# Selective state-space scan block with routed experts over four batches

A Trainium2 kernel in raw Bass, and a series of changes to it. Each change is traced through the code, then its result is given.

The kernel runs four batches of sixteen blocks, each 128 channels by 512 time steps, and splits every block into eight slots of two states. ACT forms decays with `Exp`, DVE multiplies `du` by `Bb` and scans into `h`, Pool multiplies `h` by `Cb` in place, and PE sums the products into `yT`. Pool forms `du_s` for the next block and ACT copies it into `du`. A static `PLAN` places the projections, the layer norms and the previous batch's routing and experts into the same slots, with a tail of 240 slots after the last batch. The engines are ordered only by counting semaphores that start at `1 + start`, with `start` 0 by default, so by default a wait for `1 + k` asks for k increments.

## The inputs

The reference program's inputs, by name, type and shape:

~~~text
x: float32 [4, 1024, 1024]
ctx_1024: float32 [4, 1024, 512]
L0_xattn_in_proj_w: float32 [1024, 512]
L0_xattn_conv_w: float32 [1024, 4]
L0_xattn_conv_b: float32 [1024]
L0_xattn_x_proj_w: float32 [64, 1024]
L0_xattn_dt_proj_w: float32 [1024, 32]
L0_xattn_dt_proj_b: float32 [1024]
L0_xattn_A_log: float32 [1024, 16]
L0_xattn_D: float32 [1024]
L0_ffn_switch_w: float32 [8, 1048576]
L0_ffn_switch_b: float32 [8]
L0_ffn_w1: float32 [8, 64, 64]
L0_ffn_b1: float32 [8, 64]
L0_ffn_w2: float32 [8, 64, 64]
L0_ffn_b2: float32 [8, 64]
L0_ffn_w3: float32 [1024, 1024]
L0_ffn_b3: float32 [1024]
~~~

## The kernel

This version passes the check below. Parts that the changes do not touch are left out, as marked.

~~~python
from contextlib import ExitStack
import concourse.bass as bass
from concourse import mybir
F32 = mybir.dt.float32
U32 = mybir.dt.uint32
ALU = mybir.AluOpType
ACT = mybir.ActivationFunctionType
AX = mybir.AxisListType
P = 128
NB, L, DI, DM = 4, 1024, 1024, 512
T = 512
TH = L // T
TB = T // P
J = DI // P
N = 16
DR = 32
DC = 4
E = 8
HD = 64
DK = DM // P
EPS = 1e-5
PAIRS = N // 2
HL = DC - 1
SD = 128
SWL = DI // SD
QD = 512
NQ = DI // QD
RA = 4
RH = 3
SLOTS = PAIRS
STEPS = TH * J
ALL = NB * STEPS
AHEAD = 10
UR = 10
POOLED = ()
NV = N - len(POOLED)
TAIL = 240
W3C = 4
RING_A, RING_B, RING_T = 8, 3, 19
S, F0, F1, F2, YT, DU, M0, M1 = 0, 1, 2, 3, 4, 5, 6, 7
def conv_slot(st):
    return 2 if st % J == J - 1 else 1
def pooled(n):
    return n % 2 == 1 and n // 2 in POOLED
VEC = [n for n in range(N) if not pooled(n)]
class Schedule:
    def __init__(self):
        self.slots = [[[] for _ in range(STEPS * SLOTS if b < NB else TAIL)] for b in range(NB + 1)]
        rows = []
        for b in range(NB):
# ... lines 51 to 71 left out
    def add(self, b, t, *what):
        self.slots[b][t].append(what)
# ... lines 74 to 217 left out
PLAN = Schedule()
def build(nc, x, ctxT, w_inT, conv_w, conv_b, x_projT, dt_projT, dt_b, A_log, D, sw, sw_b,
          w1T, b1, w2T, b2, w3T, b3, out):
    x1_d = nc.dram_tensor("x1_scratch", (NB, L, DI), F32, kind="Internal").ap()
    bc_d = nc.dram_tensor("bc_scratch", (NB * TH, 2 * N, T), F32, kind="Internal").ap()
    with ExitStack() as ctx:
        def sb(name, shape, dt=F32):
            return ctx.enter_context(nc.sbuf_tensor(name, shape, dt))
        counts = []
        def sem(name, start=0):
            s = ctx.enter_context(nc.semaphore(name))
            counts.append((s, 1 + start))
            return s
        ident = sb("ident", [P, P])
        ones = sb("ones", [P, P])
        diag = sb("diag", [P, 32])
        iota = sb("iota", [P, E])
        minus_half = sb("minus_half", [P, 1])
        xpw = sb("xpw", [P, J, DR + 2 * N])
        dtw = sb("dtw", [P, DI])
        cw = sb("cw", [P, J, DC])
        cb = sb("cb", [P, J])
        Dv = sb("Dv", [P, J])
        Av = sb("Av", [P, J * N])
        b1c = sb("b1c", [P, E])
        b2c = sb("b2c", [P, E])
        b3c = sb("b3c", [P, J])
        swb = sb("swb", [P, E])
        ctxs = sb("ctxs", [P, DK, T])
        win = sb("win", [P, 2, DK, P])
        halo = sb("halo", [P, J, HL])
        cw9 = sb("cw9", [P, J, HL, HL])
        edge9 = sb("edge9", [P, J, HL, HL])
        edge = sb("edge", [P, J, HL])
        u = sb("u", [P, UR, T])
        dtaug = sb("dtaug", [DR + 1, T])
        Bb = sb("Bb", [P, N, T])
        Cb = sb("Cb", [P, N, T])
        delta = sb("delta", [P, 2, T])
        dA = sb("dA", [P, RA, T])
        du_s = sb("du_s", [P, T])
        duB_s = sb("duB_s", [P, 2, T])
# ... lines 260 to 289 left out
        def sw_tiles(a, n):
            flat = a.rearrange("p a b -> p (a b)").rearrange("p (n e d) -> p n e d", n=n, e=E)
            return [flat[:, k] for k in range(n)]
# ... lines 293 to 301 left out
        dense = ctx.enter_context(nc.psum_tensor("dense", [P, 8, T], F32))
# ... lines 303 to 374 left out
        CONSTS = 13
        MASKS = 3
# ... lines 377 to 380 left out
        def turns(slot):
            for b in range(NB + 1):
                for t in range(len(PLAN.slots[b])):
                    slot(b, t)
        def bank_of(b, *name):
            return PLAN.use[(b, *name)][0]
        def count(b, *name):
            return PLAN.use[(b, *name)][1]
        def last_step(b, st, what):
            return count(b, what, st - 1) + 1 if st else count(b - 1, what, STEPS - 1) + 1
        def late(b, t, q):
            return t % SLOTS == q and (t >= SLOTS or b > 0) and (b < NB or t < SLOTS)
        def chunk_block(G):
            return G // STEPS, G // J % TH, G % J
        def vec_index(g, n):
            return NV * g + sum(m < n for m in VEC)
        def pool_index(g, n):
            return len(POOLED) * g + sum(pooled(m) for m in range(n))
        def f_index(b, k):
            return 2 * TB * b + k
        def logit_batch(b, k):
            return b - 1 if k >= TB else b
        def sw_index(b, k, i):
            return SWL * f_index(logit_batch(b, k), k) + i
        def sw_tile(b, k, i):
            m = SWL * (k % TB) + i
            if k < TB:
                return ring_b[m % RING_B], sw_b_loaded[m % RING_B], 1 + 16 * (b * len(range(m % RING_B, SWL * TB, RING_B)) + m // RING_B + 1)
            if b < NB:
                r = m % RING_A
                return ring_a[r], sw_a_loaded[r], 1 + 16 * ((b - 1) * len(range(r, SWL * TB, RING_A)) + m // RING_A + 1)
            return ring_t[m % RING_T], sw_t_loaded[m % RING_T], 1 + 16 * (m // RING_T + 1)
        def ln1_fills(i):
            return sum(what == "ln1" for _, what, _ in PLAN.ring[i % 2:i + 1:2])
        def row_of(b, what, k):
            if (b, what, k) in PLAN.fill:
                i = PLAN.fill[(b, what, k)]
                return row[:, i % 2, :], row_loaded[i % 2], 1 + 16 * (i // 2 + 1)
            i = k - TB - 2 if what == "logits" else 2 + k
            return tail_rows[i], tail_row_loaded[i], 1 + 16
        def turn_index(b, uu, k):
            return 2 * TB * (b - 1) + TB * uu + k
        def half(uu):
            return 1 - uu
        def xT_of(b, uu):
            return xT_tail if b == NB and uu else xT[:]
        def hs_of(b, hp):
            return hs_tail if b == NB and hp % 2 else hs[:]
        def part_index(b, uu, dh, k, c):
            a, z = (dh, uu) if b == NB else (uu, dh)
            return 2 * NQ * TB * W3C * (b - 1) + W3C * (TB * (NQ * a + z) + k) + c
        def w3_of(b, uu, dh, c):
            if b < NB:
                return w3h, w3_loaded[c], 1 + 16 * (2 * NQ * (b - 1) + NQ * uu + dh + 1)
            if dh == 0:
                return w3h, w3_loaded[c], 1 + 16 * (2 * NQ * (b - 1) + 1)
            return w3_tail, w3_tail_loaded[c], 1 + 16
        @block.sync
        def _(sync):
            e = sync
            def load_row(p, src):
                e.dma_start(row[:, p, :], src.rearrange("o p d -> p (o d)")).then_inc(row_loaded[p], 16)
            def load_win(G, j):
                e.dma_start(win[:, G % 2], w_inT[j]) \
                    .then_inc(win_loaded[G % 2], 16)
            def load_ctx(b, th):
                e.dma_start(ctxs[:], ctxT[b:b + 1, :, th * T:(th + 1) * T]
                            .rearrange("o (k p) t -> p (o k) t", p=P)).then_inc(ctx_loaded, 16)
            def load_bc(c, q):
                for i, dst in ((0, Bb), (N, Cb)):
                    e.dma_start(dst[:, 2 * q:2 * q + 2, :], bc_d[c:c + 1, i + 2 * q:i + 2 * q + 2, :]
                                .rearrange("o n t -> (o n) t").partition_broadcast(P)).then_inc(bc_loaded[q], 16)
            def load_xz(b, th, j):
                e.dma_start(xz[:], x[b:b + 1, j * P:(j + 1) * P, th * T:(th + 1) * T]
                            .rearrange("o e t -> (o e) t")).then_inc(xz_loaded, 16)
# ... lines 456 to 458 left out
            with nc.allow_non_contiguous_dma(reason="small weights, once"):
                for dst, src in (
                    (cw[:], conv_w.rearrange("(j p) k -> p j k", p=P)),
                    (cb[:], conv_b.rearrange("(j p) -> p j", p=P)),
                    (xpw[:], x_projT.rearrange("(j p) k -> p j k", p=P)),
                    (Dv[:], D.rearrange("(j p) -> p j", p=P)),
                    (Av[:].rearrange("p (j n) -> p j n", n=N), A_log.rearrange("(j p) n -> p j n", p=P)),
                    (b1c[0:HD], b1.rearrange("e f -> f e")),
                    (b1c[HD:P], b1.rearrange("e f -> f e")),
                    (b2c[0:HD], b2.rearrange("e d -> d e")),
                    (b2c[HD:P], b2.rearrange("e d -> d e")),
                    (swb[:], sw_b.partition_broadcast(P)),
                    (b3c[:], b3.rearrange("(j p) -> p j", p=P)),
                    (dtw[0:DR], dt_projT),
                    (dtw[DR:DR + 1], dt_b),
                ):
                    e.dma_start(dst, src).then_inc(const_loaded, 16)
            for G in range(2, AHEAD + 1):
                if G <= J and G >= 1:
                    k = G - 2
                    if k >= 2:
                        e.wait_ge(row_free[k % 2], 1 + k // 2)
                    load_row(k % 2, x[0:1, k * P:(k + 1) * P, :])
                e.wait_ge(xin_done, 1 + G)
                load_win(G, G % J)
# ... lines 484 to 488 left out
            e.wait_ge(bc_stored, 1 + 16)
            for q in range(PAIRS):
                load_bc(0, q)
            load_xz(0, 0, 0)
# ... lines 493 to 495 left out
            def row_unused(i):
                b, what, k = PLAN.ring[i - 2]
                if what == "ln1":
                    e.wait_ge(row_free[i % 2], 1 + ln1_fills(i - 2))
                if what == "logits":
                    e.wait_ge(sw_used, 1 + sw_index(b, k, SWL - 1) + 1)
                    if k >= TB:
                        e.wait_ge(tr_done, 1 + 2 * turn_index(b, 0, k - TB) + 2)
                if what == "turn":
                    e.wait_ge(tr_done, 1 + 2 * turn_index(b, 1, k) + 2)
            def load_x1(dst, done, b, k):
                e.wait_ge(x1_stored, 1 + 16 * (STEPS * (b + 1) if k >= TB else STEPS * b + J))
                e.dma_start(dst, x1_d[b:b + 1, k * P:(k + 1) * P, :].rearrange("o p d -> p (o d)")).then_inc(done, 16)
            def reload_bc(g, c, q):
                if q == 0:
                    e.wait_ge(bc_stored, 1 + 16 * (c + 1))
                e.wait_ge(duB_done, 1 + vec_index(g, 2 * q + 2))
                e.wait_ge(duB_s_done, 1 + pool_index(g, 2 * q + 2))
                e.wait_ge(prod_done, 1 + 1 + PAIRS * g + q + 1)
                load_bc(c, q)
            def slot(b, t):
                st, q = divmod(t, SLOTS)
                g, c = STEPS * b + st, TH * b + st // J
                if late(b, t, 4):
                    e.wait_ge(x1_done, 1 + g)
                    bo, th, j = chunk_block(g - 1)
                    e.dma_start(x1_d[bo:bo + 1, th * T:(th + 1) * T, j * P:(j + 1) * P]
                                .rearrange("o (k p) e -> p (o k) e", p=P), xt[:]).then_inc(x1_stored, 16)
                if b < NB:
                    th, j = divmod(st, J)
                    if q == 5 and g + AHEAD + 1 < ALL:
                        e.wait_ge(xin_done, 1 + g + AHEAD + 1)
                        load_win(g + AHEAD + 1, (g + AHEAD + 1) % J)
# ... lines 529 to 536 left out
                    if q == 6:
                        e.wait_ge(x1_stored, 1 + 16 * g)
                        e.dma_start(xt[:], x[b:b + 1, th * T:(th + 1) * T, j * P:(j + 1) * P]
                                    .rearrange("o (k p) e -> p (o k) e", p=P)).then_inc(xt_loaded, 16)
                    if q == 7 and g + 1 < ALL:
                        e.wait_ge(zT_done, 1 + g + 1)
                        load_xz(*chunk_block(g + 1))
# ... lines 544 to 546 left out
                for what, *a in PLAN.slots[b][t]:
                    if what == "row_load":
                        i = PLAN.fill[(b, *a)]
                        row_unused(i)
                        k = a[1]
                        if a[0] == "ln1":
                            load_row(i % 2, x[b + 1:b + 2, k * P:(k + 1) * P, :])
                        else:
                            load_x1(row[:, i % 2, :], row_loaded[i % 2], logit_batch(b, k) if a[0] == "logits" else b - 1, k)
                    elif what == "tail_row":
                        k = a[0]
                        if k >= 2:
                            e.wait_ge(duB_done, 1 + vec_index(ALL - 1, 2 * (k - 1)))
                            e.wait_ge(duB_s_done, 1 + pool_index(ALL - 1, 2 * (k - 1)))
                        load_x1(tail_rows[k], tail_row_loaded[k], NB - 1, TB + 2 + k if k < 2 else k - 2)
                    elif what == "sw_load":
                        k, i = a
                        m = SWL * (k % TB) + i
                        ring = RING_B if k < TB else RING_A if b < NB else RING_T
                        if m >= ring:
                            e.wait_ge(sw_used, 1 + sw_index(b, k, i) - ring + 1)
                        elif k < TB:
                            if b:
                                e.wait_ge(sel_step, 1 + 9 * b)
                        elif m < RING_B:
                            e.wait_ge(sw_used, 1 + sw_index(b, TB, 0))
                        elif b < NB and m == RING_B:
                            e.wait_ge(o_done, 1 + 2 * J * (b - 1))
                        elif b < NB or m < RING_B + 4:
                            e.wait_ge(part_done, 1 + part_index(b, 0, 0, 0, 0))
                        elif m < RING_B + 4 + PAIRS:
                            e.wait_ge(prod_done, 1 + 1 + PAIRS * (ALL - 1) + m - RING_B - 4 + 1)
                        else:
                            n = N // 2 + 2 * (m - RING_B - 4 - PAIRS + 1)
                            e.wait_ge(duB_done, 1 + vec_index(ALL - 1, n))
                            e.wait_ge(duB_s_done, 1 + pool_index(ALL - 1, n))
                        dst, done, _ = sw_tile(b, k, i)
                        e.dma_start(dst, sw[k * P:(k + 1) * P, i]).then_inc(done, 16)
                    elif what == "experts":
                        if b < NB:
# ... lines 587 to 620 left out
        def _(pool):
            e = pool
            e.memset(ident[:], 0.0).then_inc(ident_step, 1)
            e.wait_ge(ident_step, 2)
            e.affine_select(out=ident[:], in_=ident[:], compare_op=ALU.not_equal, fill=1.0, base=0,
                            pattern=[[-1, P]], channel_multiplier=1).then_inc(ident_step, 1)
            e.wait_ge(masks, 1 + MASKS)
            def ln1_rstd(b):
                e.wait_ge(ln1_step, 1 + 3 * J * (b + 1))
                e.wait_ge(zn_done, 1 + STEPS * b)
                e.tensor_tensor(r1[:], mv1[:, :, 1], minus_half[:, 0:1].broadcast_to([P, J]), ALU.pow).then_inc(ln1_rs, 1)
            e.wait_ge(const_loaded, 1 + 16 * CONSTS)
            e.memset(cw9[:], 0.0).then_inc(edge_step, 1)
# ... lines 634 to 637 left out
            def edges(b):
# ... lines 639 to 648 left out
                e.tensor_tensor(edge[:], edge[:], cb[:].unsqueeze(2).broadcast_to([P, J, HL]), ALU.add) \
                    .then_inc(edge_done, 1)
            def du_of(g, delta_ready):
                e.wait_ge(evac[S], delta_ready)
                e.wait_ge(du_done, 1 + g)
                e.tensor_tensor(du_s[:], delta[:, g % 2, :], u[:, g % UR, :], ALU.mult).then_inc(du_s_done, 1)
                e.wait_ge(du_s_done, 1 + g + 1)
            def times_b(g, q):
                n, i = 2 * q + 1, pool_index(g, 2 * q + 1)
                if g % J == 0:
                    e.wait_ge(bc_loaded[q], 1 + 32 * (g // J + 1))
                if i >= 2:
                    e.wait_ge(h_done, 1 + scan_of_pooled(i - 2) + 1)
                e.tensor_tensor(duB_s[:, i % 2, :], du_s[:], Bb[:, n, :], ALU.mult).then_inc(duB_s_done, 1)
            def scan_of_pooled(i):
                g, k = divmod(i, len(POOLED))
                return N * g + 2 * POOLED[k] + 1
# ... lines 666 to 668 left out
            for q in (0, 1):
                if q in POOLED:
                    times_b(0, q)
            def slot(b, t):
                st, q = divmod(t, SLOTS)
                g, c = STEPS * b + st, TH * b + st // J
                if late(b, t, 3):
                    e.wait_ge(xt_loaded, 1 + 16 * g)
                    e.wait_ge(yg_done, 1 + g)
                    e.tensor_tensor(xt[:], szT[:], xt[:], ALU.add).then_inc(x1_done, 1)
                if b < NB:
                    th, j = divmod(st, J)
                    s = 2 * (q % RH)
                    e.wait_ge(h_done, 1 + N * g + 2 * q + 2)
                    if th == 0:
                        e.tensor_copy(state[:, j * N + 2 * q:j * N + 2 * q + 2], h[:, s:s + 2, T - 1]) \
                            .then_inc(saved, 1)
                    if j == 0:
                        e.wait_ge(bc_loaded[q], 1 + 32 * (c + 1))
                    if th == 0:
                        e.wait_ge(saved, 1 + PAIRS * (J * b + j) + q + 1)
                    e.tensor_tensor(h[:, s:s + 2, :], h[:, s:s + 2, :], Cb[:, 2 * q:2 * q + 2, :],
                                    ALU.mult).then_inc(prod_done, 1)
                    if q == 4 and g + 1 < ALL:
                        du_of(g + 1, 1 + count(b, "v", st) + 1)
                    ahead = divmod(PAIRS * g + q + 2, PAIRS)
                    if ahead[0] < ALL and ahead[1] in POOLED:
                        times_b(*ahead)
                    if st == STEPS - 2 and q == 4 and b + 1 < NB:
                        edges(b + 1)
                for what, *a in PLAN.slots[b][t]:
                    if what == "rstd":
                        k = a[0]
                        f = f_index(logit_batch(b, k), k)
                        e.wait_ge(mv_step, 1 + 5 * f + 5)
                        p = logit_batch(b, k) % 2
                        if logit_batch(b, k) >= 2:
                            e.wait_ge(renorm_done, 1 + TB * (logit_batch(b, k) - 1))
                        e.tensor_tensor(r2[:, p, k:k + 1], mv[:, 1:2], minus_half[:, 0:1], ALU.pow).then_inc(rs_done, 1)
                        e.wait_ge(rs_done, 1 + f + 1)
                        e.tensor_tensor(nm2[:, p, k:k + 1], mv[:, 2:3], r2[:, p, k:k + 1], ALU.mult).then_inc(nm_done, 1)
                    elif what == "ln1_rstd":
                        ln1_rstd(b + 1)
            turns(slot)
        @block.tensor
        def _(pe):
            e = pe
            def in_proj(loads, par, bank, wait):
                e.wait_ge(win_loaded[par], 1 + 16 * loads)
                e.wait_ge(evac[bank], 1 + wait)
                for k in range(DK):
                    mm = e.matmul(dense[:, bank, :], win[:, par, k, :], ctxs[:, k, :],
                                  start=(k == 0), stop=(k == DK - 1))
                mm.then_inc(xin_done, 1)
            def x_proj(c, th, wait):
                e.wait_ge(u_done, 1 + J * (c + 1))
                e.wait_ge(evac[S], 1 + wait)
                x_proj_part(c, range(J // 2))
            def x_proj_part(c, blocks):
                for k in blocks:
                    mm = e.matmul(dense[0:DR + 2 * N, S, :], xpw[:, k, :], u[:, (J * c + k) % UR, :],
                                  start=(k == 0), stop=(k == J - 1))
                    if k == J - 1:
                        mm.then_inc(xdbl_done, 1)
            def before_softplus(c, j, wait):
                e.wait_ge(dtrows_done, 1 + c + 1)
                e.wait_ge(evac[S], 1 + wait)
                e.matmul(dense[:, S, :], dtw[0:DR + 1, j * P:(j + 1) * P], dtaug[:], start=True, stop=True) \
                    .then_inc(v_done, 1)
            def sum_pair(g, q):
                e.wait_ge(prod_done, 1 + 1 + PAIRS * g + q + 1)
                for i in (0, 1):
                    for k in range(TB):
                        mm = e.matmul(yT[:, k, :], h[:, 2 * (q % RH) + i, k * P:(k + 1) * P], ident[:],
                                      is_transpose=True, start=False, stop=(q == PAIRS - 1 and i == 1),
                                      skip_group_check=True)
                mm.then_inc(prod_summed, 1)
# ... lines 746 to 757 left out
            def slot(b, t):
# ... lines 759 to 761 left out
                for what, *a in PLAN.slots[b][t]:
# ... lines 763 to 783 left out
                    elif what == "hidden":
# ... lines 785 to 790 left out
                        for i in (0, 1):
                            bank = bank_of(b, *name, i)
                            e.wait_ge(evac[bank], 1 + count(b, *name, i))
                            e.matmul(dense[:, bank, :], w1s[HD * i:HD * i + HD].rearrange("p k f -> p (k f)"),
                                     xT_of(b, uu)[HD * i:HD * i + HD, hp, :], start=True, stop=True).then_inc(hid_done, 1)
                    elif what == "expert_out":
                        uu, hp = a
# ... lines 798 to 806 left out
                    elif what == "in_proj":
                        G = STEPS * b + a[0] + AHEAD
# ... lines 809 to 836 left out
                for what, *a in PLAN.slots[b][t]:
# ... lines 838 to 851 left out
                                          weights[:, :, 32 * n:32 * n + 32],
                                          start=first, stop=(k % TB == TB - 1 and i == SWL - 1))
                        mm.then_inc(sw_used, 1)
                    elif what == "tile":
                        uu, dh, k, part = a
                        bank = bank_of(b, "tile", uu, dh, k)
                        w3, loaded, value = w3_of(b, uu, dh, part)
                        if part == 0:
                            if dh == 0 and k == 0:
                                last = ("expert_out", uu, J - 1)
                                e.wait_ge(evac[bank_of(b, *last)], 1 + count(b, *last) + 1)
                            e.wait_ge(evac[bank], 1 + count(b, "tile", uu, dh, k))
                            for n in range(QD // P):
                                column = QD // P * dh + n
                                e.matmul(dense[:, bank, n * P:(n + 1) * P], b3c[:, column:column + 1].broadcast_to([P, P]),
                                         ident[:], is_transpose=True, start=(n == 0), stop=False, skip_group_check=True)
                        e.wait_ge(loaded, value)
                        for d in range(J // W3C * part, J // W3C * (part + 1)):
                            mm = e.matmul(dense[:, bank, :], xT_of(b, uu)[:, d, k * P:(k + 1) * P], w3[:, d, :],
                                          start=False, stop=(d == J - 1), skip_group_check=True)
                        mm.then_inc(part_done, 1)
            turns(slot)
        @block.scalar
        def _(act):
            e = act
            e.wait_ge(const_loaded, 1 + 16 * CONSTS)
            e.activation(Av[:], Av[:], ACT.Exp).then_inc(a_ready, 1)
            def tap_one(G, bank, batch, th, j):
                e.wait_ge(xin_done, 1 + 1 + G + 1)
                e.wait_ge(u_done, 1 + G)
                if th == 0:
                    e.wait_ge(edge_done, 1 + batch)
                    e.copy(halo[:, j, :], dense[:, bank, T - HL:T]).then_inc(halo_done, 1)
                    e.activation(u[:, G % UR, :], dense[:, bank, :], ACT.Identity, scale=cw[:, j, HL:DC],
                                 bias=cb[:, j:j + 1]).then_inc(first_tap, 1)
                else:
                    if j == 0:
                        e.wait_ge(edge_done, 1 + batch + 1)
                    for i in range(HL):
                        a = e.activation(u[:, G % UR, i:i + 1], dense[:, bank, i:i + 1], ACT.Identity,
                                         scale=cw[:, j, HL:DC], bias=edge[:, j, i:i + 1])
                    a.then_inc(col_done, 1)
                    e.activation(u[:, G % UR, HL:T], dense[:, bank, HL:T], ACT.Identity, scale=cw[:, j, HL:DC],
                                 bias=cb[:, j:j + 1]).then_inc(first_tap, 1)
            def silu_u(G, bank, evacs):
                e.wait_ge(evac[bank], 1 + evacs)
                e.activation(u[:, G % UR, :], u[:, G % UR, :], ACT.Silu).then_inc(u_done, 1)
            def split_rows(c):
                e.wait_ge(xdbl_done, 1 + c + 1)
                e.wait_ge(bc_stored, 1 + 16 * c)
                e.copy(dtaug[0:DR], dense[0:DR, S, :]).then_inc(dtrows_done, 1)
                e.copy(bcs, dense[DR:DR + 2 * N, S, :]).then_inc(evac[S], 1)
            def softplus_a(g, p):
                e.wait_ge(v_done, 1 + g + 1)
                e.activation(delta[:, p, :], dense[:, S, :], ACT.Abs).then_inc(sp_step, 1)
                e.wait_ge(sp_step, 1 + 3 * g + 1)
                e.activation(delta[:, p, :], delta[:, p, :], ACT.Exp, scale=-1.0).then_inc(sp_step, 1)
            def softplus_b(g, p):
                e.wait_ge(sp_step, 1 + 3 * g + 2)
                e.activation(delta[:, p, :], delta[:, p, :], ACT.Ln, bias=1.0).then_inc(sp_step, 1)
            def copy_du(g):
                e.wait_ge(du_s_done, 1 + g + 1)
                e.wait_ge(duB_done, 1 + NV * g)
                e.copy(du[:], du_s[:]).then_inc(du_done, 1)
            def exp_ln_table():
                e.preload_act_table_set("natural_log_exp_and_others")
# ... lines 918 to 926 left out
            softplus_b(0, 0)
            copy_du(0)
            e.wait_ge(a_ready, 3)
            def slot(b, t):
                st, q = divmod(t, SLOTS)
                g, c = STEPS * b + st, TH * b + st // J
                G = g - 1 + AHEAD
                if b < NB and late(b, t, 0) and st % J == J - 1 and c + 1 < NB * TH:
                    split_rows(c + 1)
                if b < NB and late(b, t, conv_slot(st)) and G < ALL:
                    e.wait_ge(du_s_done, 1 + g)
                    tap_one(G, S, *chunk_block(G))
                if b < NB:
                    th, j = divmod(st, J)
                    if q == 0:
                        e.wait_ge(prod_summed, 1 + PAIRS * g + 1)
                        e.activation(uD[:], u[:, g % UR, :], ACT.Copy, scale=Dv[:, j:j + 1]).then_inc(uD_done, 1)
                        e.wait_ge(evac[S], 1 + (last_step(b, st, "v") if g else AHEAD // 2 + 2))
                    for n in (2 * q, 2 * q + 1):
                        if pooled(n):
                            e.wait_ge(h_done, 1 + max(N * g + n - 1, 0))
                            dst = dense[:, M1, :]
                        else:
                            i = vec_index(g, n)
                            if i >= RA:
                                e.wait_ge(h_done, 1 + N * ((i - RA) // NV) + VEC[(i - RA) % NV] + 1)
                            dst = dA[:, i % RA, :]
                        e.activation(dst, delta[:, st % 2, :], ACT.Exp,
                                     scale=Av[:, j * N + n:j * N + n + 1]).then_inc(dA_done, 1)
                    if q == 3:
                        if st == 0:
                            e.wait_ge(ln1_done, 1 + b + 1)
                        e.wait_ge(xz_loaded, 1 + 16 * (g + 1))
                        e.activation(xz[:], xz[:], ACT.Identity, scale=r1[:, j:j + 1], bias=nm1[:, j:j + 1]) \
                            .then_inc(zn_done, 1)
                    if q == SLOTS - 1 and g + 1 < ALL:
                        copy_du(g + 1)
                    if q == 4 and g + 1 < ALL:
                        e.wait_ge(du_s_done, 1 + g)
                        softplus_a(g + 1, (st + 1) % 2)
                        softplus_b(g + 1, (st + 1) % 2)
                    if q == 6:
                        e.wait_ge(x1_done, 1 + g)
                        if g and G < ALL:
                            silu_u(G, S, last_step(b, st, "in_proj"))
                        e.wait_ge(zT_done, 1 + g + 1)
                        e.activation(szT[:].rearrange("p k e -> p (k e)"), dense[:, S, :], ACT.Silu) \
                            .then_inc(evac[S], 1)
                        exp_ln_table()
                for what, *a in PLAN.slots[b][t]:
                    if what == "norm":
# ... lines 978 to 983 left out
                    elif what == "pexp":
                        e.wait_ge(route_step, 1 + 5 * (b - 1) + 2)
                        e.activation(rt[:, 1, :], rt[:, 0, :], ACT.Exp, bias=rt[:, 6, 0:1],
                                     accum_out=rt[:, 6, 1:2]).then_inc(pexp_done, 1)
                    elif what == "renorm":
# ... lines 989 to 1018 left out
        def _(dve):
            e = dve
            e.memset(ones[:], 1.0).then_inc(masks, 1)
            e.memset(minus_half[:, 0:1], -0.5).then_inc(masks, 1)
            e.memset(dtaug[DR:DR + 1], 1.0).then_inc(masks, 1)
# ... lines 1024 to 1026 left out
            e.wait_ge(set_up, 1 + E)
            e.tensor_copy(diag[:], ident[:, 0:32]).then_inc(set_up, 1)
            for i in range(1, 4):
                e.wait_ge(set_up, 1 + E + i)
                e.tensor_tensor(diag[:], diag[:], ident[:, 32 * i:32 * i + 32], ALU.add).then_inc(set_up, 1)
            e.wait_ge(a_ready, 2)
            e.tensor_scalar(Av[:], Av[:], -1.0, None, ALU.mult).then_inc(a_ready, 1)
            def tap(G, k, j, bank):
                n = DC - 2 - k
                e.wait_ge(conv_step, 1 + 2 * G + n)
                s = HL - k
                i = e.scalar_tensor_tensor(out=u[:, G % UR, s:T], in0=dense[:, bank, 0:T - s], scalar=cw[:, j, k:k + 1],
                                           in1=u[:, G % UR, s:T], op0=ALU.mult, op1=ALU.add)
                if k:
                    i.then_inc(conv_step, 1)
                else:
                    i.then_inc(evac[bank], 1)
            def ln1_stats(b, k, fill):
                p = fill % 2
                n = 3 * J * b + 3 * k
                e.wait_ge(row_loaded[p], 1 + 16 * (fill // 2 + 1))
                e.bn_stats(bst[:, 0, :], row[:, p, 0:T]).then_inc(ln1_step, 1)
                e.bn_stats(bst[:, 1, :], row[:, p, T:DI]).then_inc(row_free[p], 1)
                e.wait_ge(ln1_step, 1 + n + 1)
                e.wait_ge(row_free[p], 1 + ln1_fills(fill))
                e.bn_aggr(mv1[:, k, :], bst[:].rearrange("p a b -> p (a b)")).then_inc(ln1_step, 1)
                e.wait_ge(ln1_step, 1 + n + 2)
                e.tensor_scalar(mv1[:, k, 1:2], mv1[:, k, 1:2], EPS, None, ALU.add).then_inc(ln1_step, 1)
                e.wait_ge(ln1_step, 1 + n + 3)
            def ln1_shift(b):
                e.wait_ge(ln1_rs, 1 + b + 1)
                e.scalar_tensor_tensor(out=nm1[:], in0=mv1[:, :, 0], scalar=-1.0, in1=r1[:], op0=ALU.mult,
                                       op1=ALU.mult).then_inc(ln1_done, 1)
                e.wait_ge(ln1_done, 1 + b + 1)
            def softplus_c(g, p, waits):
                e.wait_ge(sp_step, 1 + 3 * g + 3)
                e.scalar_tensor_tensor(out=delta[:, p, :], in0=dense[:, S, :], scalar=0.0, in1=delta[:, p, :],
                                       op0=ALU.max, op1=ALU.add).then_inc(evac[S], 1)
                e.wait_ge(evac[S], 1 + waits + 1)
            for G in range(AHEAD):
# ... lines 1067 to 1073 left out
            def slot(b, t):
# ... lines 1075 to 1077 left out
                if late(b, t, 2):
                    e.wait_ge(evac[S], 1 + last_step(b, st, "zT"))
                    e.wait_ge(prod_summed, 1 + PAIRS + PAIRS * g)
                    e.tensor_tensor(szT[:], yT[:], szT[:], ALU.mult).then_inc(yg_done, 1)
                for what, *a in PLAN.slots[b][t]:
                    if what == "stats":
# ... lines 1084 to 1093 left out
                        e.tensor_scalar(mv[:, 1:2], mv[:, 1:2], EPS, None, ALU.add).then_inc(mv_step, 1)
                        e.tensor_scalar(mv[:, 2:3], mv[:, 0:1], -1.0, None, ALU.mult).then_inc(mv_step, 1)
                    elif what == "diagonal":
                        grp = a[0]
# ... lines 1098 to 1118 left out
                        bank = bank_of(b, "tile", uu, dh, k)
                        n = part_index(b, uu, dh, k, 0) // W3C
                        e.wait_ge(part_done, 1 + part_index(b, uu, dh, k, W3C - 1) + 1)
                        e.wait_ge(res_loaded[n % 2], 1 + 16 * (n // 2 + 1))
                        e.tensor_tensor(res[:, n % 2], dense[:, bank, :], res[:, n % 2], ALU.add) \
                            .then_inc(evac[bank], 1)
                    elif what == "ln1_stats":
                        ln1_stats(b + 1, a[0], PLAN.fill[(b, "ln1", a[0])])
                    elif what == "ln1_shift":
                        ln1_shift(b + 1)
                if b == NB:
                    return
                def times_b(g, n):
                    e.wait_ge(du_done, 1 + g + 1)
                    if N * g + n >= 2:
                        e.wait_ge(h_done, 1 + N * g + n - 1)
                    e.tensor_tensor(duB[:, n % 2, :], du[:], Bb[:, n, :], ALU.mult).then_inc(duB_done, 1)
                if g == 0 and q == 0:
                    e.wait_ge(bc_loaded[0], 1 + 32)
                    for n in (0, 1):
                        if n in VEC:
                            times_b(0, n)
                G, jc = g - 1 + AHEAD, (g - 1 + AHEAD) % J
                conv = late(b, t, conv_slot(st)) and G < ALL
                if conv:
                    e.wait_ge(first_tap, 1 + G + 1)
                    tap(G, 2, jc, S)
                for n in (2 * q, 2 * q + 1):
                    if pooled(n):
                        i = pool_index(g, n)
                        e.wait_ge(duB_s_done, 1 + i + 1)
                        decay, inflow = dense[:, M1, :], duB_s[:, i % 2, :]
                    else:
                        e.wait_ge(duB_done, 1 + vec_index(g, n) + 1)
                        decay, inflow = dA[:, vec_index(g, n) % RA, :], duB[:, n % 2, :]
                    e.wait_ge(dA_done, 1 + N * g + n + 1)
                    if n % 2 == 0:
                        e.wait_ge(prod_summed, 1 + PAIRS + PAIRS * g + (q - RH + 1 if q >= RH else min(q - 1, 0)))
                    if th:
                        e.wait_ge(saved, 1 + PAIRS * (J * (b + 1)))
                    e.tensor_tensor_scan(h[:, 2 * (q % RH) + n % 2, :], decay, inflow,
                                         state[:, j * N + n:j * N + n + 1] if th else 0.0, ALU.mult, ALU.add) \
                        .then_inc(h_done, 1)
                    if conv:
                        tap(G, 1 - n % 2, jc, S)
# ... lines 1164 to 1177 left out
            def route1(b, before):
                r = 5 * (b - 1)
                e.wait_ge(lg_done, 1 + b)
                e.tensor_tensor(rt[:, 0, :], dense[:, F0, 0:E], swb[:], ALU.add).then_inc(evac[F0], 1)
                e.wait_ge(evac[F0], 1 + before + 1)
                e.max(rt[:, 4, :], rt[:, 0, :]).then_inc(route_step, 1)
                e.wait_ge(route_step, 1 + r + 1)
                e.tensor_scalar(rt[:, 6, 0:1], rt[:, 4, 0:1], -1.0, None, ALU.mult).then_inc(route_step, 1)
            def route2(b):
                r, n = 5 * (b - 1), 9 * (b - 1)
                e.wait_ge(pexp_done, 1 + b)
                e.reciprocal(rt[:, 6, 2:3], rt[:, 6, 1:2]).then_inc(route_step, 1)
                e.wait_ge(route_step, 1 + r + 3)
                e.tensor_scalar(rt[:, 2, :], rt[:, 1, :], rt[:, 6, 2:3], None, ALU.mult).then_inc(route_step, 1)
                e.wait_ge(route_step, 1 + r + 4)
                e.max(rt[:, 3, :], rt[:, 2, :]).then_inc(route_step, 1)
                e.wait_ge(route_step, 1 + r + 5)
                e.max_index(idx[:], rt[:, 3, :], rt[:, 2, :]).then_inc(top_step, 1)
# ... lines 1196 to 1198 left out
                for i in (0, 1):
# ... lines 1200 to 1203 left out
                    e.tensor_scalar(hot[lo:lo + HD, 3, :], iota[lo:lo + HD], rt[lo:lo + HD, 5, i:i + 1],
                                    rt[lo:lo + HD, 3, i:i + 1], ALU.is_equal, ALU.mult).then_inc(top_step, 1)
                e.wait_ge(top_step, 1 + 9 * (b - 1) + 8)
                e.tensor_scalar(rt[:, 4, :], hot[:, 0, :], rt[:, 3, 0:1], None, ALU.mult).then_inc(top_step, 1)
                e.wait_ge(top_step, 1 + 9 * (b - 1) + 9)
                e.scalar_tensor_tensor(out=rt[:, 4, :], in0=hot[:, 1, :], scalar=rt[:, 3, 1:2], in1=rt[:, 4, :],
                                       op0=ALU.mult, op1=ALU.add).then_inc(sel_step, 1)
                e.wait_ge(experts_loaded, 1 + 64 * b)
                done = 1
                for src, on, dst in ((w12[:, 0], hot[:, 0, :], w1s[:, 0, :]), (w12[:, 0], hot[:, 1, :], w1s[:, 1, :]),
# ... lines 1214 to 1217 left out
                    e.wait_ge(sel_step, 1 + n + done + 1)
                    e.tensor_reduce(dst, wt.rearrange("p e f -> p f e"), AX.X, ALU.add).then_inc(sel_step, 1)
                    done += 2
                e.tensor_tensor_reduce(lgm[:, :, 0], b1c[:], hot[:, 2, :], 1.0, 0.0, ALU.mult, ALU.add,
# ... lines 1222 to 1227 left out
def kernel(**inputs):
# ... lines 1229 to 1232 left out
    def get(name):
        return _np.asarray(inputs[name])
# ... lines 1235 to 1256 left out
    for name, a in laid.items():
        a = _np.ascontiguousarray(a)
        arrays[f"in_{name}"] = a
        args.append(nc.dram_tensor(f"in_{name}", a.shape, _mybir.dt.from_np(a.dtype), kind="ExternalInput").ap())
    args.append(nc.dram_tensor("out_0", (NB, L, DI), _mybir.dt.float32, kind="ExternalOutput").ap())
# ... lines 1262 to 1265 left out
~~~

## The check

Each version is built for the chip and then run in the instruction-level simulator with its race detector on. The run must end, and the outputs must be finite and agree with the reference within bounds. A version can fail by a data race (a PSUM bank conflict among them), a semaphore race, a deadlock, NaN or inf, wrong values, a read of memory that it has not written, or a refusal by the build. The simulator fills memory that was never written with NaN and refuses most reads of bytes that still belong to an earlier tile.

## Change 1, to the kernel above

~~~diff
--- before.py
+++ after.py
@@ -25,6 +25,7 @@
 SWL = DI // SD
 QD = 512
 NQ = DI // QD
+B3 = 64
 RA = 4
 RH = 3
 SLOTS = PAIRS
@@ -32,7 +33,8 @@
 ALL = NB * STEPS
 AHEAD = 10
 UR = 10
-POOLED = ()
+POOLED = (0, 1, 2, 3, 4, 7)
+NEXT_POOLED = {0: 2, 1: 3, 2: 4, 4: 7, 6: 8, 7: 9}
 NV = N - len(POOLED)
 TAIL = 240
 W3C = 4
@@ -241,7 +243,6 @@
         Av = sb("Av", [P, J * N])
         b1c = sb("b1c", [P, E])
         b2c = sb("b2c", [P, E])
-        b3c = sb("b3c", [P, J])
         swb = sb("swb", [P, E])
         ctxs = sb("ctxs", [P, DK, T])
         win = sb("win", [P, 2, DK, P])
@@ -468,7 +469,7 @@
                     (b2c[0:HD], b2.rearrange("e d -> d e")),
                     (b2c[HD:P], b2.rearrange("e d -> d e")),
                     (swb[:], sw_b.partition_broadcast(P)),
-                    (b3c[:], b3.rearrange("(j p) -> p j", p=P)),
+                    (dtw[B3:B3 + 1], b3.rearrange("(o d) -> o d", o=1)),
                     (dtw[0:DR], dt_projT),
                     (dtw[DR:DR + 1], dt_b),
                 ):
@@ -689,9 +690,9 @@
                         e.wait_ge(saved, 1 + PAIRS * (J * b + j) + q + 1)
                     e.tensor_tensor(h[:, s:s + 2, :], h[:, s:s + 2, :], Cb[:, 2 * q:2 * q + 2, :],
                                     ALU.mult).then_inc(prod_done, 1)
-                    if q == 4 and g + 1 < ALL:
+                    if q == 5 and g + 1 < ALL:
                         du_of(g + 1, 1 + count(b, "v", st) + 1)
-                    ahead = divmod(PAIRS * g + q + 2, PAIRS)
+                    ahead = divmod(PAIRS * g + NEXT_POOLED[q], PAIRS) if q in NEXT_POOLED else (ALL, 0)
                     if ahead[0] < ALL and ahead[1] in POOLED:
                         times_b(*ahead)
                     if st == STEPS - 2 and q == 4 and b + 1 < NB:
@@ -861,14 +862,12 @@
                                 last = ("expert_out", uu, J - 1)
                                 e.wait_ge(evac[bank_of(b, *last)], 1 + count(b, *last) + 1)
                             e.wait_ge(evac[bank], 1 + count(b, "tile", uu, dh, k))
-                            for n in range(QD // P):
-                                column = QD // P * dh + n
-                                e.matmul(dense[:, bank, n * P:(n + 1) * P], b3c[:, column:column + 1].broadcast_to([P, P]),
-                                         ident[:], is_transpose=True, start=(n == 0), stop=False, skip_group_check=True)
+                            e.matmul(dense[:, bank, :], ones[B3:B3 + 1, :], dtw[B3:B3 + 1, dh * QD:(dh + 1) * QD],
+                                     start=True, stop=False)
                         e.wait_ge(loaded, value)
                         for d in range(J // W3C * part, J // W3C * (part + 1)):
                             mm = e.matmul(dense[:, bank, :], xT_of(b, uu)[:, d, k * P:(k + 1) * P], w3[:, d, :],
-                                          start=False, stop=(d == J - 1), skip_group_check=True)
+                                          start=False, stop=(d == J - 1))
                         mm.then_inc(part_done, 1)
             turns(slot)
         @block.scalar
~~~

The change moves the odd states of six pairs to the Pool path, reschedules `times_b` through `NEXT_POOLED` and `du_of` to slot 5, and adds the `b3` bias by a one-row matmul. Two things are to be checked: whether `du_s` keeps a block's product until that block's last `times_b` has read it, and whether bank `M1` is free whenever a pooled decay occupies it.

`times_b` reads block g's product from `du_s`, and `du_of(g + 1, ...)` overwrites it. `NEXT_POOLED` puts `times_b(g, 7)` at slot 4 and `du_of` now stands at slot 5, so Pool issues the read first. Slot 5 waits `h_done` for N * g + 12 scans; the last pooled one among them is n = 9, fed by pair 4. `du_of` adds `evac[S]` from the softplus and `du_done` from `copy_du(g)`. Pair 7's scan, n = 15, belongs to slot 7.

In blocks 0 to 7, `th == 0`, and slot 5 waits `saved` for a Pool copy issued behind the read. Block 8 has th = 1, so `du_of(9, ...)` writes `du_s` unordered with `times_b(8, 7)`. A chip would likely not be harmed: the Trainium skill's GPSIMD page gives each Q7 core the same sixteen partitions of every instruction, one share after another.

For `M1`, ACT waits for N * g + n - 1 scans, through n - 2, so the preceding decay is consumed. The race on `du_s` remains.

Verdict: it fails with a data race.

Result: the version failed with a data race.

~~~text
RaceCondition: Single-core race (core 0)
WRITE(du_s) without proper synchronization with prior op READ(du_s) which is Pool instruction #220, but this WRITE is only synchronized with Pool instructions through #216.
Prior Instruction I-2652 :  PL TensorTensor wait:S[h_done]>=137 out=[dt.float32@duB_s_set+512:[[1024, 128], [1, 512]]] in=[dt.float32@du_s_set:[[512, 128], [1, 512]], dt.float32@Bb_set+7680:[[8192, 128], [1, 512]]] op=AluOpType.mult  update:S[duB_s_done]++1
Current Instruction I-2658 :  PL TensorTensor wait:S[du_done]>=10 out=[dt.float32@du_s_set:[[512, 128], [1, 512]]] in=[dt.float32@delta_set+512:[[1024, 128], [1, 512]], dt.float32@u_set+4608:[[5120, 128], [1, 512]]] op=AluOpType.mult  update:S[du_s_done]++1
~~~

## Change 2, to the kernel above

~~~diff
--- before.py
+++ after.py
@@ -25,6 +25,7 @@
 SWL = DI // SD
 QD = 512
 NQ = DI // QD
+B3 = 64
 RA = 4
 RH = 3
 SLOTS = PAIRS
@@ -241,7 +242,6 @@
         Av = sb("Av", [P, J * N])
         b1c = sb("b1c", [P, E])
         b2c = sb("b2c", [P, E])
-        b3c = sb("b3c", [P, J])
         swb = sb("swb", [P, E])
         ctxs = sb("ctxs", [P, DK, T])
         win = sb("win", [P, 2, DK, P])
@@ -468,7 +468,7 @@
                     (b2c[0:HD], b2.rearrange("e d -> d e")),
                     (b2c[HD:P], b2.rearrange("e d -> d e")),
                     (swb[:], sw_b.partition_broadcast(P)),
-                    (b3c[:], b3.rearrange("(j p) -> p j", p=P)),
+                    (dtw[B3:B3 + 1], b3.rearrange("(o d) -> o d", o=1)),
                     (dtw[0:DR], dt_projT),
                     (dtw[DR:DR + 1], dt_b),
                 ):
@@ -861,14 +861,12 @@
                                 last = ("expert_out", uu, J - 1)
                                 e.wait_ge(evac[bank_of(b, *last)], 1 + count(b, *last) + 1)
                             e.wait_ge(evac[bank], 1 + count(b, "tile", uu, dh, k))
-                            for n in range(QD // P):
-                                column = QD // P * dh + n
-                                e.matmul(dense[:, bank, n * P:(n + 1) * P], b3c[:, column:column + 1].broadcast_to([P, P]),
-                                         ident[:], is_transpose=True, start=(n == 0), stop=False, skip_group_check=True)
+                            e.matmul(dense[:, bank, :], ones[B3:B3 + 1, :], dtw[B3:B3 + 1, dh * QD:(dh + 1) * QD],
+                                     start=True, stop=False)
                         e.wait_ge(loaded, value)
                         for d in range(J // W3C * part, J // W3C * (part + 1)):
                             mm = e.matmul(dense[:, bank, :], xT_of(b, uu)[:, d, k * P:(k + 1) * P], w3[:, d, :],
-                                          start=False, stop=(d == J - 1), skip_group_check=True)
+                                          start=False, stop=(d == J - 1))
                         mm.then_inc(part_done, 1)
             turns(slot)
         @block.scalar
~~~

The change stores `b3` in row `B3` of `dtw` and opens each tile's accumulation with one matmul against a row of `ones`, replacing four transposes of `b3c`. Two things are to be checked: whether row `B3` of `dtw` and of `ones` is written before the first tile reads it, and whether the `start=True` matmul leaves the whole bank holding the bias for later matmuls to accumulate onto.

`dt_projT` fills rows 0 to 31 of `dtw`, `dt_b` row 32, and the new transfer row 64, which no other entry of the list touches. The list still has 13 entries, matching `CONSTS`. DVE's first memset sets all 128 rows of `ones` and counts in `masks`. Pool waits `1 + MASKS` and `1 + 16 * CONSTS` before its first product, and PE's `sum_pair` waits on those products. `part_index` counts from `b - 1`, so tiles begin in batch 1's turns, behind batch 0's sums on PE. Both rows are written by then.

The opening matmul contracts over one row, both operands starting at partition 64. Its output is 128 partitions by 512 fp32, one whole 2 KiB bank, already released through `evac[bank]`. The Trainium skill's PSUM page says a group's first matmul clears the bank's written bits, overwrites, and sets the bits of its columns. Each row then holds `b3` from dh * 512 onward, and eight `start=False` matmuls add to it, stopping at d = 7.

Verdict: it passes the check.

Result: the version passed the check.

## Change 3, on top of change 2

~~~diff
--- before.py
+++ after.py
@@ -33,7 +33,7 @@
 ALL = NB * STEPS
 AHEAD = 10
 UR = 10
-POOLED = ()
+POOLED = (0, 1, 2, 3, 4, 7)
 NV = N - len(POOLED)
 TAIL = 240
 W3C = 4
~~~

The change fills `POOLED` with six pairs, so their odd states take inflow from `duB_s` and decay from bank `M1`, while the order of Pool's calls stays as it was. Two things are to be checked: whether each half of `duB_s` is scanned before `times_b` rewrites it, and whether `du_s` still holds block g when `times_b` forms each of that block's pooled pairs.

`duB_s` has two halves chosen by `i % 2`, and `pool_index` numbers six pooled products per block. Before writing, `times_b` waits `h_done` for `scan_of_pooled(i - 2) + 1` scans, and i - 2 is the product that last used that half. Pair 7 of block g has i = 6g + 5, so it waits for pair 3's odd scan, N * g + 8 scans. Each half is scanned before it is rewritten.

`du_s` is a single buffer. `ahead` is pair q + 2, so slots 0, 1 and 2 of block g form pairs 2, 3 and 4; slots 3 and 4 name pairs 5 and 6, outside `POOLED`. At slot 4, `du_of(g + 1, ...)` writes the next block's `delta` times `u` into `du_s` and waits for `du_s_done`.

Slot 5 then reaches pair 7, and `times_b(g, 7)` multiplies that new `du_s` by `Bb[:, 15, :]`. The accesses are ordered, but the product belongs to other channels. In blocks 0 to 62, scan n = 15 takes this inflow, and state 15 contributes wrong values.

Verdict: it gives wrong values.

Result: the version gave wrong values.

~~~text
output 0 (4, 1024, 1024): relative error 6.762e-02 (under 2e-2 is asked for); farthest at (0, 319, 902): 27.534631729125977 for -3.021385669708252
~~~

## Change 4, to the kernel above

~~~diff
--- before.py
+++ after.py
@@ -943,15 +943,8 @@
                         e.activation(uD[:], u[:, g % UR, :], ACT.Copy, scale=Dv[:, j:j + 1]).then_inc(uD_done, 1)
                         e.wait_ge(evac[S], 1 + (last_step(b, st, "v") if g else AHEAD // 2 + 2))
                     for n in (2 * q, 2 * q + 1):
-                        if pooled(n):
-                            e.wait_ge(h_done, 1 + max(N * g + n - 1, 0))
-                            dst = dense[:, M1, :]
-                        else:
-                            i = vec_index(g, n)
-                            if i >= RA:
-                                e.wait_ge(h_done, 1 + N * ((i - RA) // NV) + VEC[(i - RA) % NV] + 1)
-                            dst = dA[:, i % RA, :]
-                        e.activation(dst, delta[:, st % 2, :], ACT.Exp,
+                        e.wait_ge(h_done, 1 + N * g + n)
+                        e.activation(dA[:, n % RA, :], delta[:, st % 2, :], ACT.Exp,
                                      scale=Av[:, j * N + n:j * N + n + 1]).then_inc(dA_done, 1)
                     if q == 3:
                         if st == 0:
@@ -959,10 +952,7 @@
                         e.wait_ge(xz_loaded, 1 + 16 * (g + 1))
                         e.activation(xz[:], xz[:], ACT.Identity, scale=r1[:, j:j + 1], bias=nm1[:, j:j + 1]) \
                             .then_inc(zn_done, 1)
-                    if q == SLOTS - 1 and g + 1 < ALL:
-                        copy_du(g + 1)
                     if q == 4 and g + 1 < ALL:
-                        e.wait_ge(du_s_done, 1 + g)
                         softplus_a(g + 1, (st + 1) % 2)
                         softplus_b(g + 1, (st + 1) % 2)
                     if q == 6:
@@ -1128,16 +1118,22 @@
                         ln1_shift(b + 1)
                 if b == NB:
                     return
+                def bank(n):
+                    return (N * st + n) % 2
                 def times_b(g, n):
-                    e.wait_ge(du_done, 1 + g + 1)
-                    if N * g + n >= 2:
-                        e.wait_ge(h_done, 1 + N * g + n - 1)
-                    e.tensor_tensor(duB[:, n % 2, :], du[:], Bb[:, n, :], ALU.mult).then_inc(duB_done, 1)
+                    e.wait_ge(h_done, 1 + RA - 1 + N * g + n - 1)
+                    e.tensor_tensor(duB[:, bank(n), :], du[:], Bb[:, n, :], ALU.mult).then_inc(duB_done, 1)
+                def du_of(g):
+                    e.wait_ge(duB_done, 1 + N * g)
+                    e.tensor_tensor(du[:], delta[:, g % 2, :], u[:, g % UR, :], ALU.mult).then_inc(du_done, 1)
                 if g == 0 and q == 0:
+                    du_of(0)
+                    e.wait_ge(du_done, 1 + 1)
                     e.wait_ge(bc_loaded[0], 1 + 32)
-                    for n in (0, 1):
-                        if n in VEC:
-                            times_b(0, n)
+                    e.tensor_tensor(duB[:, 0, :], du[:], Bb[:, 0, :], ALU.mult).then_inc(duB_done, 1)
+                    e.tensor_tensor(duB[:, 1, :], du[:], Bb[:, 1, :], ALU.mult).then_inc(duB_done, 1)
+                if q == SLOTS - 1 and g + 1 < ALL:
+                    du_of(g + 1)
                 G, jc = g - 1 + AHEAD, (g - 1 + AHEAD) % J
                 conv = late(b, t, conv_slot(st)) and G < ALL
                 if conv:
~~~

The change has the vector engine compute `du` itself, drops the per-block `copy_du`, and rewrites the waits around `dA` and `duB` for a path without pooling. Two things are to be checked: whether the `h_done` value awaited in `times_b` is reachable without scans queued behind that wait, and whether `du` and `du_done` are updated only by `du_of`, given the `copy_du(0)` in the prologue.

`h_done` counts scans: Pool takes `1 + N * g + 2 * q + 2` to mean that both scans of pair q are in. `times_b` now waits `1 + RA - 1 + N * g + n - 1`, which with RA = 4 asks for N * g + n + 2 scans. Product 2 of block 0 needs scans 0 to 3, while scan 2 waits `duB_done` for product 2, so that circle cannot open. Products 0 and 1 are written out without `times_b`, ahead of it, so a fault there is met first.

Those two products read `du` after DVE's `du_of(0)` writes it. ACT's prologue still runs `copy_du(0)`, which writes `du`, in bank `DU` = 5, and also raises `du_done`. It waits for Pool's `du_s_done` and for `duB_done` at `1 + NV * 0`, no product at all. DVE's wait for `du_done` at 2 can be met by either writer.

Nothing orders ACT's write against DVE's read for product 1. By the Trainium skill's PSUM page, two engines on one bank and quadrant at once collide, and data can be corrupted.

Verdict: it fails with a data race.

Result: the version failed with a data race.

~~~text
PsumBankConflict: PSUM bank conflict (core 0): Activation WRITE(dense) and the earlier DVE READ(dense) both use PSUM bank 5, partitions 0-31, and nothing orders them: the earlier instruction is DVE instruction #83 and engine Activation is only synchronized with DVE instructions through #80. Two engines may not access one 2048-byte PSUM bank within the same 32-partition quadrant at the same time, reads included and whether or not their bytes overlap (here partitions 0-127 on DVE and 0-127 on Activation): the bank is one single-ported RAM per partition and the hardware does not arbitrate. On trn2 the NEFF runs to completion and NRT reports TRAINIUM_NC_ERROR_TYPE_PSUM_COLLISION (NRT_EXEC_COMPLETED_WITH_ERR, code 1004), a colliding read can return corrupted data and a colliding Activation or DVE write is mostly dropped; measured for every pairing of a PE write, an Activation read or write and a DVE read or write in one block, clean across quadrants and across banks. Order the two with a semaphore wait, or put them on different banks. (neuron-cc's scheduler fences such pairs, in a pass concourse does not run; Tile serializes the accesses to each PSUM bank.)
[cut]
~~~
